# A change to a kernel

A Trainium2 kernel in Tile. Each change is traced through the code before it is run; then its result is given, and at the end why.

## The inputs

From the reference program:

~~~python
kernel_name = 'mk_cond_resid_d4_seqx_r4_20ee24'
~~~

The reference program's inputs, by name, type and shape:

~~~text
x: float32 [4, 512, 512]
cond_2048: float32 [4, 512]
L0_cond_W_emb: float32 [512, 1024]
L0_cond_b_emb: float32 [1024]
L0_cond_g_norm: float32 [512]
L0_cond_W_qkv: float32 [512, 1536]
L0_cond_g_q: float32 [32]
L0_cond_g_k: float32 [32]
L0_cond_W_out: float32 [512, 512]
L1_cond_W_ih: float32 [512, 1536]
L1_cond_W_hh: float32 [512, 1536]
L1_cond_b_ih: float32 [1536]
L1_cond_b_hh: float32 [1536]
L3_cond_b: float32 [512]
~~~

## The kernel

This version passes the check below.

~~~python
from contextlib import ExitStack
import concourse.bass as bass
import concourse.tile as tile
from concourse import mybir
from concourse.masks import make_identity
F16 = mybir.dt.float16
F32 = mybir.dt.float32
I32 = mybir.dt.int32
AF = mybir.ActivationFunctionType
ALU = mybir.AluOpType
AX = mybir.AxisListType
ENG = mybir.EngineType
B, T, D, H = 4, 512, 512, 16
P = 128
NB = T // 32
EPS = 1e-6
WS = 256.0
IWS = 1.0 / WS
KS_SCALE = 32.0
PE_SLOT = 1280
class Task:
    def __init__(self, name, deps=(), chunks=(), stages=(), acq=(), rel=(), settle=0, stage_lag=None, after=(), prio=0):
        self.name, self.deps, self.chunks, self.stages = name, list(deps), list(chunks), list(stages)
        self.acq, self.rel, self.settle = list(acq), list(rel), settle
        self.after = list(after)
        self.prio = prio
        self.ci = 0
        self.si = 0
        self.started = False
        self.pe_step = None
        self.next_stage = None
        self.done = None
        self.stage_lag = stage_lag or [1] * len(self.stages)
class Queue:
    def __init__(self, caps):
        self.free = dict(caps)
        self.pending = []
        self.step = 0
    def add(self, tasks):
        self.pending = sorted(self.pending + list(tasks), key=lambda t: t.prio)
    def _ready(self, t):
        return (all(d.done is not None and d.done <= self.step for d in t.deps)
                and all(d.started for d in t.after))
    def _start(self, t):
        if t.started:
            return True
        if not self._ready(t):
            return False
        need = {}
        for tag in t.acq:
            need[tag] = need.get(tag, 0) + 1
        if any(self.free[tag] < n for tag, n in need.items()):
            return False
        for tag in t.acq:
            self.free[tag] -= 1
        t.started = True
        return True
    def _finish_chunks(self, t):
        t.pe_step = self.step
        t.next_stage = self.step + (t.stage_lag[0] if t.stages else 0)
        if not t.stages:
            self._complete(t)
    def _complete(self, t):
        t.done = self.step + t.settle
        for tag in t.rel:
            self.free[tag] += 1
    def head(self, budget):
        left = dict(budget)
        for t in self.pending:
            if t.done is not None:
                continue
            if not t.chunks and not t.started and self._start(t):
                t.pe_step = self.step
                t.next_stage = self.step
                if not t.stages:
                    self._complete(t)
                    continue
            if t.started and t.ci >= len(t.chunks) and t.si < len(t.stages) and t.next_stage <= self.step:
                ops = t.stages[t.si]
                cost = {}
                for e, c, _ in ops:
                    cost[e] = cost.get(e, 0) + c
                if all(left.get(e, 1e9) >= c or left.get(e) == budget.get(e) for e, c in cost.items()):
                    for e, c, fn in ops:
                        if e in left:
                            left[e] -= c
                        fn()
                    t.si += 1
                    if t.si == len(t.stages):
                        self._complete(t)
                    else:
                        t.next_stage = self.step + t.stage_lag[t.si]
        self.pending = [t for t in self.pending if t.done is None]
    def pe(self, budget):
        left = budget
        for t in self.pending:
            if t.done is not None or t.ci >= len(t.chunks):
                continue
            if not self._start(t):
                continue
            while t.ci < len(t.chunks) and t.chunks[t.ci][0] <= left:
                c, fn = t.chunks[t.ci]
                fn()
                left -= c
                t.ci += 1
            if t.ci == len(t.chunks):
                self._finish_chunks(t)
        self.pending = [t for t in self.pending if t.done is None]
        return budget - left
    def flush(self, until):
        n = 0
        while not all(t.done is not None and t.done <= self.step for t in until):
            self.head({})
            self.pe(1e9)
            self.step += 1
            n += 1
            assert n < 10000, [t.name for t in until if t.done is None]
def body(ctx, tc, x, cond, W_emb, b_emb, g_norm, W_qkv, g_q, g_k, W_out, W_ih, W_hh, b_ih, b_hh, L3_b, out):
    nc = tc.nc
    PS = bass.MemoryType.PSUM
    cst = ctx.enter_context(tc.tile_pool(name="cst", bufs=1))
    drm = ctx.enter_context(tc.tile_pool(name="drm", bufs=1, space=bass.MemoryType.DRAM))
    pg = ctx.enter_context(tc.tile_pool(name="pg", bufs=1, space=PS))
    pb = ctx.enter_context(tc.tile_pool(name="pb", bufs=1, space=PS))
    X = pg.tile([P, 256], F32, name="X")
    Y = pg.tile([P, 128], F32, name="Y")
    def pm(name):
        return pb.tile([P, 512], F32, name=name, tag="m", bufs=2)
    ident = cst.tile([P, P], F32, name="ident")
    make_identity(nc, ident)
    bones = cst.tile([P, 4], F32, name="bones")
    nc.vector.tensor_reduce(bones, ident.rearrange("p (q s) -> p q s", q=4), AX.X, ALU.add)
    brow = cst.tile([P, 1], F32, name="brow")
    nc.vector.tensor_reduce(brow, ident.rearrange("p (q s) -> p q s", q=4)[:, :, 4:8], AX.XY, ALU.add)
    rows = cst.tile([34, P], F32, name="rows")
    VT = cst.tile([P, 34], F32, name="VT")
    gnT, beT, l3T = VT[:, 0:4], VT[:, 4:12], VT[:, 12:16]
    condT = VT[:, 16:32].rearrange("p (b j) -> p j b", j=4)
    gkk = cst.tile([P, 1], F32, name="gkk")
    def load_rows():
        nc.sync.dma_start(rows[16:32, :], cond.rearrange("b (j p) -> (b j) p", p=P))
        nc.sync.dma_start(rows[0:4, :], g_norm.rearrange("(j p) -> j p", p=P))
        nc.sync.dma_start(rows[4:12, :], b_emb.rearrange("(j p) -> j p", p=P))
        nc.sync.dma_start(rows[12:16, :], L3_b.rearrange("(j p) -> j p", p=P))
        for n, g in ((32, g_q), (33, g_k)):
            nc.sync.dma_start(rows[n:n + 1, :].rearrange("o (q s) -> o q s", q=4),
                              g.unsqueeze(0).unsqueeze(0).to_broadcast([1, 4, 32]))
        pvt = pm("pvt")
        nc.tensor.transpose(pvt[:, 0:34], rows, ident[0:34, 0:34])
        nc.vector.tensor_copy(VT, pvt[:, 0:34])
        nc.vector.tensor_tensor(gkk, VT[:, 32:33], VT[:, 33:34], ALU.mult)
        nc.vector.tensor_scalar(gkk, gkk, float(32.0 ** -0.5) * KS_SCALE, 1.0, ALU.mult, ALU.mult)
    AC = cst.tile([P, 4, 4], F32, name="AC")
    SC = cst.tile([P, 4, 4], F32, name="SC")
    RS = cst.tile([P, NB], F32, name="RS")
    Whi = cst.tile([P, 4, 4, 3, P], F16, name="Whi")
    Wlo = cst.tile([P, 4, 4, 3, P], F16, name="Wlo")
    V = cst.tile([P, 16, D], F32, name="V")
    bias = cst.tile([P, 3, 4, P], F32, name="bias")
    bhn = cst.tile([P, P], F32, name="bhn")
    zz = cst.tile([P, 512], F16, name="zz")
    ZT = [cst.tile([P, 2, 16, 4], F32, name=f"ZT{i}") for i in range(2)]
    D0 = [cst.tile([P, 16, 2], F32, name=f"D0{i}") for i in range(2)]
    CC = [cst.tile([P, 4, 4, 4], F16, name=f"CC{i}") for i in range(2)]
    for i in range(2):
        nc.gpsimd.memset(ZT[i], 1.0)
        nc.gpsimd.memset(ZT[i][:, :, :, 0:1], 0.0)
        nc.gpsimd.memset(D0[i], 0.0)
        nc.gpsimd.memset(CC[i], 0.0)
    nc.gpsimd.memset(zz, 0.0)
    for qq in range(4):
        nc.tensor.matmul(X[32 * qq:32 * qq + 32, :], zz[:, 0:32], zz[:, 0:256], start=True, stop=True, skip_group_check=True)
        nc.tensor.matmul(Y[32 * qq:32 * qq + 32, :], zz[:, 0:32], zz[:, 0:128], start=True, stop=True, skip_group_check=True)
    KD = drm.tile([2, 4, P, B, T], F16, name="KD")
    WD = {n: drm.tile([P, 2, 4, D], F16, name=f"WD{n}") for n in ("o", "q", "r", "z", "n")}
    GD = [drm.tile([4, B, 32, 3, P], F32, name=f"GD{i}") for i in range(NB)]
    def rsqrt(dst, v, n, pool, e):
        y = pool.tile([P, n], F32, name="nw_y", tag=f"nwy{n}", bufs=2)
        nc.vector.tensor_scalar(y.bitcast(I32), v.bitcast(I32), 1, None, ALU.logical_shift_right)
        nc.vector.tensor_scalar(y.bitcast(I32), y.bitcast(I32), -1.0, float(0x5F3759DF), ALU.mult, ALU.add)
        vh = pool.tile([P, n], F32, name="nw_v", tag=f"nwv{n}", bufs=2)
        e.tensor_scalar(vh, v, -0.5, 1.0, ALU.mult, ALU.mult)
        for it in range(3):
            t = pool.tile([P, n], F32, name="nw_t", tag=f"nwt{n}", bufs=2)
            e.tensor_tensor(t, y, y, ALU.mult)
            t2 = pool.tile([P, n], F32, name="nw_u", tag=f"nwu{n}", bufs=2)
            e.tensor_tensor(t2, t, vh, ALU.mult)
            o = dst if it == 2 else pool.tile([P, n], F32, name="nw_y", tag=f"nwy{n}", bufs=2)
            if e is nc.vector:
                e.scalar_tensor_tensor(o, t2, 1.5, y, ALU.add, ALU.mult)
            else:
                t3 = pool.tile([P, n], F32, name="nw_w", tag=f"nww{n}", bufs=2)
                e.tensor_scalar(t3, t2, 1.0, 1.5, ALU.mult, ALU.add)
                e.tensor_tensor(o, t3, y, ALU.mult)
            y = o
    EARLY = ("xT", "QS", "qh", "ql", "sq", "rv", "rq", "mx", "nb", "ls", "rqs", "nrq")
    ear = ctx.enter_context(tc.tile_pool(name="ear", bufs=1))
    def at(name, shape, dt=F32, bufs=1, tag=None):
        return (ear if name in EARLY else att).tile(shape, dt, name=name, tag=tag or name, bufs=bufs)
    def x_rows(i):
        return x[:, 32 * i:32 * i + 32, :]
    def load_x(i):
        xb = at("xb", [P, D])
        nc.sync.dma_start(xb, x_rows(i))
        return xb
    def transpose4(dst, src):
        for j in range(4):
            nc.tensor.transpose(dst[:, 128 * j:128 * j + 128], src[:, 128 * j:128 * j + 128], ident)
    def ab(t):
        return t.rearrange("p j b -> p (j b)").unsqueeze(2).to_broadcast([P, 16, 32])
    def lt(name, shape, dt=F32, bufs=1, tag=None):
        return lat.tile(shape, dt, name=name, tag=tag or name, bufs=bufs)
    KSC, WSC = {}, {}
    def load_ks(c):
        ks = lt("KS", [96, 2, B, T], F16, bufs=3)
        for part, src in ((0, 0), (1, 1), (2, 0)):
            nc.sync.dma_start(ks[32 * part:32 * part + 32],
                              KD[src, c // 2, 64 * (c % 2):64 * (c % 2) + 64].rearrange("(q d) b t -> d q b t", q=2))
        return ks
    def load_w(n):
        w = lt("WT", [P, 2, 4, D], F16, bufs=3)
        nc.sync.dma_start(w, WD[n])
        return w
    X1 = {}
    last = dict(S=[], TP=[], R=[])
    q_ = Queue(dict(m=2, s=3, O=1, P=4, PT=5, xb=1, xT=2, xn=1, QS=2, q=1, KS=3, WT=3, o=1, gi=1, x1=3, L=2))
    def block_tasks(i, first=False):
        tl = []
        s = {}
        def add(*a, pr, **k):
            t = Task(*a, prio=100 * i + pr, **k)
            tl.append(t)
            return t
        def ldx():
            s["xb"] = load_x(i)
        def mky():
            s["y"] = at("y", [P, D])
            nc.gpsimd.tensor_scalar(s["y"], s["xb"], RS[:, i:i + 1], 1.0, ALU.mult, ALU.mult)
        pre_tasks = []
        if not first:
            LX = add(f"LX{i}", pr=-72, acq=["xb", "xT"], stages=[[("DMA", 0, ldx)], [("Pool", 670, mky)]], stage_lag=[0, 2], settle=1)
        def t1a():
            s["px"] = pm("px")
            transpose4(s["px"], s["xb"])
        def t1b():
            s["py"] = pm("pyb")
            transpose4(s["py"], s["y"])
        def t1s0():
            s["xT"] = at("xT", [P, D], bufs=2)
            nc.scalar.activation(s["xT"], s["px"], AF.Copy)
        def t1s1():
            s["xn"] = at("xn", [P, D])
            nc.vector.tensor_tensor(s["xn"].rearrange("p (a t) -> p a t", t=32),
                                    s["py"].rearrange("p (a t) -> p a t", t=32), ab(AC), ALU.mult)
        def t1s2():
            xm = s["xn"]
            nc.gpsimd.tensor_tensor(xm.rearrange("p (a t) -> p a t", t=32),
                                    s["xn"].rearrange("p (a t) -> p a t", t=32), ab(SC), ALU.add)
            s["xh"] = at("xh", [P, 4, P], F16)
            s["xl"] = at("xl", [P, 4, P], F16)
            xf = s["xh"].rearrange("p j t -> p (j t)")
            nc.gpsimd.tensor_scalar(xf, xm, 1.0, 1.0, ALU.mult, ALU.mult)
            nc.gpsimd.tensor_tensor(s["xl"].rearrange("p j t -> p (j t)"), xm, xf, ALU.subtract)
        if not first:
            T1 = add(f"T1{i}", pr=-70, deps=[LX], acq=["m", "xn"], chunks=[(440, t1a)],
                     stages=[[("ACT", 480, t1s0)]], rel=["m"])
            T2 = add(f"T2{i}", pr=-69, deps=[T1], acq=["m"], chunks=[(440, t1b)],
                     stages=[[("DVE", 600, t1s1), ("Pool", 3200, t1s2)]], rel=["m", "xb"], settle=2)
        def ldw(n):
            def f():
                s["w" + n] = load_w(n)
            return f
        if not first:
            LQ = add(f"LQ{i}", pr=-68, acq=["WT"], deps=last["R"], stages=[[("DMA", 0, ldw("q"))]], settle=2)
        MMS = [(a, w, k) for a, w in ((0, 0), (1, 0), (0, 1)) for k in range(4)]
        def qch(j, part):
            def f():
                if j == 0 and part == 0:
                    s["pq"] = pm("pq")
                for n in range(4 * part, 4 * part + 4):
                        a, wi, k = MMS[n]
                        xa = s[("xh", "xl")[a]][:, k]
                        o = s["pq"][:, 128 * j:128 * j + 128]
                        if first:
                            xa, o = xa[:, :, 0:32], o.rearrange("p (b t) -> p b t", b=4)
                        nc.tensor.matmul(o, s["wq"][:, wi, k, 128 * j:128 * j + 128], xa, start=(n == 0), stop=(n == 11))
            return f
        def qs0():
            s["qh"] = at("qh", [P, 4, P], F16)
            s["sq"] = at("sq", [P, 4, P])
            f4 = s["pq"].rearrange("p (j t) -> p j t", j=4)
            nc.scalar.activation(s["qh"], f4, AF.Copy, scale=IWS)
            nc.scalar.activation(s["sq"], f4, AF.Square, scale=IWS)
        def qs1():
            s["ql"] = at("ql", [P, 4, P], F16)
            f4 = s["pq"].rearrange("p (j t) -> p j t", j=4)
            nc.vector.scalar_tensor_tensor(s["ql"], f4, IWS, s["qh"], ALU.mult, ALU.subtract)
        def qs2():
            s["QS"] = at("QS", [96, 4, 4, P], F16, bufs=2)
            for part, src in ((0, "qh"), (1, "qh"), (2, "ql")):
                for q in range(4):
                    nc.sync.dma_start(s["QS"][32 * part:32 * part + 32, :, q, :], s[src][32 * q:32 * q + 32])
        if not first:
            Q = add(f"Q{i}", pr=-67, deps=[T2, LQ], acq=["m", "q", "QS"], chunks=[(225, qch(j, u)) for j in range(4) for u in range(3)],
                    stages=[[("ACT", 960, qs0), ("DVE", 600, qs1), ("DMA", 0, qs2)]], rel=["m", "WT", "xn"])
        def rch():
            s["pr"] = pm("pr")
            for j in range(4):
                nc.tensor.matmul(s["pr"][:, 4 * j:4 * j + 4], s["sq"][:, j, :], bones, start=True, stop=True)
        def rs0():
            v = at("rv", [P, 16])
            nc.vector.tensor_scalar(v, s["pr"][:, 0:16], 1.0 / 32, EPS, ALU.mult, ALU.add)
            rq = at("rq", [P, 16])
            s["mx"] = at("mx", [P, 16], bufs=2)
            s["nb"] = at("nb", [P, 16], bufs=2)
            s["ls"] = at("ls", [P, 16], bufs=2)
            rsqrt(rq, v, 16, ear, nc.gpsimd)
            s["rqs"] = at("rqs", [P, 16], bufs=2)
            nc.gpsimd.tensor_scalar(s["rqs"], rq, 1.0 / KS_SCALE, 1.0, ALU.mult, ALU.mult)
            s["nrq"] = at("nrq", [P, 16], bufs=2)
            nc.gpsimd.tensor_scalar(s["nrq"], rq, -1.0 / KS_SCALE, 1.0, ALU.mult, ALU.mult)
        if first:
            R = Task("R0")
            R.started, R.done = True, 0
            for tag in ("xT", "QS", "L"):
                q_.free[tag] -= 1
        else:
            R = add(f"R{i}", pr=-66, deps=[Q], acq=["m", "L"], chunks=[(250, rch)], stages=[[("DVE", 240, rs0)]], rel=["m", "q"], settle=1)
        last["R"] = [R]
        s["ks"], s["PX"], s["PT"] = {}, {}, {}
        def ldk(j):
            def f():
                s["ks"][j] = load_ks(j)
            return f
        LK = {}
        STask = {}
        TPs = {}
        AVs = {}
        prev_av = None
        def sch(j, q):
            def f():
                t = pb.tile([P, 512], F32, name="ps", tag="s", bufs=3)
                s[("s", j, q)] = t
                for b in range(B):
                    nc.tensor.matmul(t[32 * b:32 * b + 32, :], s["QS"][:, j, q, 32 * b:32 * b + 32],
                                     s["ks"][2 * j + q // 2][:, q % 2, b, :], start=True, stop=True, skip_group_check=True)
            return f
        def smax(j, q):
            def f():
                h = 4 * j + q
                nc.vector.tensor_reduce(s["mx"][:, h:h + 1], s[("s", j, q)], AX.X, ALU.max)
                nc.vector.tensor_tensor(s["nb"][:, h:h + 1], s["mx"][:, h:h + 1], s["nrq"][:, h:h + 1], ALU.mult)
            return f
        def sexp(j, q):
            def f():
                h = 4 * j + q
                pe_ = at("PX", [P, D], bufs=4)
                s["PX"][h] = pe_
                nc.scalar.activation(pe_, s[("s", j, q)], AF.Exp, bias=s["nb"][:, h:h + 1], scale=s["rqs"][:, h:h + 1],
                                     accum_out=s["ls"][:, h:h + 1])
            return f
        def tpch(h):
            def f():
                s[("pt", h)] = pm("ptp")
                transpose4(s[("pt", h)], s["PX"][h])
            return f
        def tps(h):
            def f():
                s["PT"][h] = at("PT", [P, 4, P], bufs=5)
                nc.scalar.activation(s["PT"][h].rearrange("p k t -> p (k t)"), s[("pt", h)], AF.Copy)
            return f
        def avch(h, half):
            def f():
                if h == 0 and half == 0:
                    s["po"] = pb.tile([P, 512], F32, name="po", tag="O", bufs=1)
                for kt in (2 * half, 2 * half + 1):
                    for b in range(B):
                        nc.tensor.matmul(s["po"][32 * b:32 * b + 32, 32 * h:32 * h + 32],
                                         s["PT"][h][:, kt, 32 * b:32 * b + 32], V[:, 4 * b + kt, 32 * h:32 * h + 32],
                                         start=(kt == 0), stop=(kt == 3), skip_group_check=True)
            return f
        for j in range(4):
            for q in range(4):
                h = 4 * j + q
                if q % 2 == 0:
                    lk = add(f"LK{i}.{h}", pr=20 + 2 * h, acq=["KS"], stages=[[("DMA", 0, ldk(h // 2))]], settle=3)
                STask[h] = add(f"S{i}.{h}", pr=20 + 2 * h, deps=[R, lk], acq=["s", "P"], after=last["S"], chunks=[(280, sch(j, q))],
                               stages=[[("DVE", 730, smax(j, q))], [("ACT", 720, sexp(j, q))]],
                               rel=["s"] + (["KS"] if q % 2 == 1 else []))
                last["S"] = [STask[h]]
                TPs[h] = add(f"TP{i}.{h}", pr=20 + 2 * h, deps=[STask[h]], after=last["TP"], acq=["m", "PT"], chunks=[(440, tpch(h))],
                             stages=[[("ACT", 490, tps(h))]], rel=["m", "P"])
                last["TP"] = [TPs[h]]
                dep = [TPs[h]] + ([prev_av] if prev_av else [])
                AVs[h] = add(f"AV{i}.{h}", pr=20 + 2 * h, deps=dep, chunks=[(228, avch(h, 0)), (228, avch(h, 1))],
                             acq=["O"] if h == 0 else [], rel=["PT"])
                prev_av = AVs[h]
        def on():
            rl = at("rl", [P, 16])
            nc.vector.reciprocal(rl, s["ls"])
            s["o"] = at("o", [P, D])
            nc.vector.tensor_tensor(s["o"].rearrange("p (h d) -> p h d", h=16), s["po"].rearrange("p (h d) -> p h d", h=16),
                                    rl.unsqueeze(2).to_broadcast([P, 16, 32]), ALU.mult)
        ON = add(f"ON{i}", pr=60, deps=[AVs[15]], acq=["o"], stages=[[("DVE", 800, on)]], stage_lag=[1], rel=["O", "QS", "L"])
        def toch():
            s["pto"] = pm("pto")
            transpose4(s["pto"], s["o"])
        def tos():
            s["oT"] = at("oT", [P, D])
            nc.scalar.activation(s["oT"], s["pto"], AF.Copy)
            s["oh"] = at("oh", [P, 4, P], F16)
            s["ol"] = at("ol", [P, 4, P], F16)
            of = s["oh"].rearrange("p j t -> p (j t)")
            nc.gpsimd.tensor_scalar(of, s["oT"], 1.0, 1.0, ALU.mult, ALU.mult)
            nc.gpsimd.tensor_tensor(s["ol"].rearrange("p j t -> p (j t)"), s["oT"], of, ALU.subtract)
        TO = add(f"TO{i}", pr=61, deps=[ON], acq=["m"], chunks=[(440, toch)], stages=[[("ACT", 480, tos)]], rel=["m"], settle=1)
        LO = add(f"LO{i}", pr=62, acq=["WT"], deps=[AVs[8]], stages=[[("DMA", 0, ldw("o"))]], settle=2)
        def woch(j, part):
            def f():
                if j == 0 and part == 0:
                    s["pw"] = pm("pw")
                for n in range(4 * part, 4 * part + 4):
                        a, wi, k = MMS[n]
                        xa = ("oh", "ol")[a]
                        nc.tensor.matmul(s["pw"][:, 128 * j:128 * j + 128], s["wo"][:, wi, k, 128 * j:128 * j + 128],
                                         s[xa][:, k, :], start=(n == 0), stop=(n == 11))
            return f
        def wos():
            xa = s["oT"]
            nc.vector.scalar_tensor_tensor(xa, s["pw"], IWS, s["oT"], ALU.mult, ALU.add)
            X1[i] = lt("x1", [P, D], bufs=3)
            nc.gpsimd.tensor_tensor(X1[i], xa, s["xT"], ALU.add)
            s["x1h"] = at("x1h", [P, 4, P], F16)
            s["x1l"] = at("x1l", [P, 4, P], F16)
            xf = s["x1h"].rearrange("p j t -> p (j t)")
            nc.gpsimd.tensor_scalar(xf, X1[i], 1.0, 1.0, ALU.mult, ALU.mult)
            nc.gpsimd.tensor_tensor(s["x1l"].rearrange("p j t -> p (j t)"), X1[i], xf, ALU.subtract)
        WO = add(f"WO{i}", pr=63, deps=[TO, LO], acq=["m", "x1"], chunks=[(225, woch(j, u)) for j in range(4) for u in range(3)],
                 stages=[[("DVE", 600, wos)]], rel=["m", "WT", "xT", "o"], settle=2)
        gis = []
        for g, n in enumerate("rzn"):
            LG = add(f"LG{i}{n}", pr=64, acq=["WT"], deps=[AVs[12]] + (gis[-1:] if g > 1 else []),
                     stages=[[("DMA", 0, ldw(n))]], settle=2)
            def gch(g, n, part):
                def f():
                    if part == 0:
                        s["pgi" + n] = pm("pgi")
                    a, wi, k = MMS[part]
                    nc.tensor.matmul(s["pgi" + n], s[("x1h", "x1l")[a]][:, k, :], s["w" + n][:, wi, k, :],
                                     start=(part == 0), stop=(part == 11))
                return f
            def gst(g, n):
                def f():
                    gs = at("gs", [P, 4, P])
                    nc.vector.tensor_tensor(gs.rearrange("p q c -> p (q c)"), s["pgi" + n],
                                            bias[:, g].rearrange("p q c -> p (q c)"), ALU.add)
                    nc.sync.dma_start(GD[i][:, :, :, g, :].rearrange("q b t c -> (b t) q c"), gs)
                return f
            gis.append(add(f"GI{i}{n}", pr=64, deps=[WO, LG], acq=["m", "gi"], chunks=[(217, gch(g, n, p)) for p in range(12)],
                           stages=[[("DVE", 600, gst(g, n))]], rel=["m", "WT", "gi"], settle=1))
        if not first:
            return tl
        def xt(xb):
            def f():
                s["xb"] = xb
                t1a()
            return f
        def qall(w, XHL):
            def f():
                s["wq"], (s["xh"], s["xl"]) = w, XHL[0]
                for j in range(4):
                    for u in range(3):
                        qch(j, u)()
            return f
        def qst():
            qs0()
            qs1()
            qs2()
        return dict(tasks=tl, xt=xt, xts=t1s0, q=qall, qs=qst, r=rch, rs=rs0)
    bt = block_tasks(0, True)
    need = {0: bt["tasks"]}
    with ExitStack() as pre_ctx:
        pre = pre_ctx.enter_context(tc.tile_pool(name="pre", bufs=1))
        pre_ctx.enter_context(tc.manual_schedule(engines={ENG.PE, ENG.DVE, ENG.Activation, ENG.Pool, ENG.SP}))
        def pt(name, shape, dt=F32, bufs=1, tag=None):
            return pre.tile(shape, dt, name=name, tag=tag or name, bufs=bufs)
        def stage(src):
            w = pt("wst", [P, 2, D], bufs=5)
            nc.sync.dma_start(w, src)
            return w
        def rows_k(w, c0, k):
            return w[128 * k:128 * k + 128, c0:c0 + 1024].rearrange("p (g c) -> p g c", g=2)
        def rows_2k(w, c0, m):
            return w[256 * m:256 * m + 256, c0:c0 + 512].rearrange("(k p) c -> p k c", p=P)
        XS = {}
        def load_xp(i):
            XS[i] = pt("xp", [P, D], bufs=8)
            nc.sync.dma_start(XS[i], x_rows(i))
        for i in range(4):
            load_xp(i)
        WE = [stage(rows_k(W_emb, 0, 0))]
        load_rows()
        WE += [stage(rows_k(W_emb, 0, k)) for k in range(1, 4)]
        WKV = pt("WKV", [P, 2, 4, 2, D], F16)
        def scale_shift():
            pss = pb.tile([P, 512], F32, name="pss", tag="s", bufs=3)
            for c in range(8):
                for k in range(4):
                    nc.tensor.matmul(pss[:, 4 * c:4 * c + 4], WE[k][:, c // 4, 128 * (c % 4):128 * (c % 4) + 128],
                                     condT[:, k, :], start=(k == 0), stop=(k == 3))
            ss = pt("ss", [P, 8, 4])
            nc.vector.tensor_tensor(ss, pss[:, 0:32].rearrange("p (c b) -> p c b", b=4),
                                    beT.unsqueeze(2).to_broadcast([P, 8, 4]), ALU.add)
            nc.vector.scalar_tensor_tensor(AC, ss[:, 0:4, :], 1.0, gnT.unsqueeze(2).to_broadcast([P, 4, 4]),
                                           ALU.add, ALU.mult)
            nc.vector.tensor_copy(SC, ss[:, 4:8, :])
        sq_ = {}
        def x_sq(kt, c):
            if c == 0:
                sq_[kt] = pt("ssq", [P, 4], bufs=2)
            junk = pt("junk", [P, D])
            nc.scalar.activation(junk, XS[4 * kt + c], AF.Square, accum_out=sq_[kt][:, c:c + 1])
        def x_newton(kt):
            v = pt("ssv", [P, 4], bufs=2)
            nc.vector.tensor_scalar(v, sq_[kt], 1.0 / D, EPS, ALU.mult, ALU.add)
            rsqrt(RS[:, 4 * kt:4 * kt + 4], v, 4, pre, nc.vector)
        YS, PY, XN, XHL = {}, {}, {}, {}
        def x_y(i):
            YS[i] = XS[i]
            nc.scalar.activation(YS[i], XS[i], AF.Copy, scale=RS[:, i:i + 1])
        def x_t(i):
            PY[i] = pm("py")
            transpose4(PY[i], YS[i])
        def x_n(i, e):
            kt = i // 4
            if i % 4 == 0:
                XHL[kt] = (pt("XH", [P, 4, B, P], F16, bufs=2), pt("XL", [P, 4, B, P], F16, bufs=2))
            XN[i] = pt("xnp", [P, D], bufs=3)
            xn = XN[i].rearrange("p (a t) -> p a t", t=32)
            nc.vector.tensor_tensor(xn, PY[i].rearrange("p (a t) -> p a t", t=32), ab(AC), ALU.mult)
            e.tensor_tensor(xn, xn, ab(SC), ALU.add)
        def x_hl(i):
            kt, c = i // 4, i % 4
            xm4 = XN[i].rearrange("p (j b t) -> p j b t", j=4, b=4)
            XH, XL = XHL[kt]
            nc.scalar.activation(XH[:, :, :, 32 * c:32 * c + 32], xm4, AF.Copy)
            nc.gpsimd.tensor_tensor(XL[:, :, :, 32 * c:32 * c + 32], xm4, XH[:, :, :, 32 * c:32 * c + 32], ALU.subtract)
        for c in range(4):
            x_sq(0, c)
        bt["xt"](XS[0])()
        bt["xts"]()
        x_newton(0)
        W4 = [stage(rows_k(W_qkv, 512, k)) for k in range(4)]
        for i in range(4, 8):
            load_xp(i)
        def kv_split(k):
            nc.scalar.activation(WKV[:, 0, k], W4[k], AF.Copy, scale=WS)
            nc.vector.scalar_tensor_tensor(WKV[:, 1, k], W4[k], WS, WKV[:, 0, k], ALU.mult, ALU.subtract)
        for c in range(4):
            x_y(c)
        x_t(0)
        x_t(1)
        scale_shift()
        for c in range(4):
            x_n(c, nc.vector)
            if c < 2:
                x_t(c + 2)
            x_hl(c)
            kv_split(c)
        def half(n, src, c0, m):
            def f(w):
                if n == "q":
                    o = wq[:, :, 2 * m:2 * m + 2]
                else:
                    o = pt("wsp", [P, 2, 2, D], F16, bufs=2)
                nc.scalar.activation(o[:, 0], w, AF.Copy, scale=WS)
                nc.vector.scalar_tensor_tensor(o[:, 1], w, WS, o[:, 0], ALU.mult, ALU.subtract)
                return [(WD[n][:, :, 2 * m:2 * m + 2, :], o)]
            return rows_2k(src, c0, m), f
        def permuted(w, scales):
            w2 = pt("w2", [P, 2, 4, P], bufs=2)
            for u in range(2):
                nc.scalar.activation(w2[:, u].rearrange("p q (j s) -> p q j s", j=4),
                                     w[:, u].rearrange("p (j q s) -> p q j s", j=4, q=4), AF.Copy, scale=scales[u])
            return w2
        def ih(gates, k, scale):
            def f(w):
                w2 = permuted(w, (scale, scale)).rearrange("p u q c -> p u (q c)")
                o = pt("wsp", [P, 2, 2, D], F16, bufs=2)
                nc.gpsimd.tensor_scalar(o[:, 0], w2, 1.0, 1.0, ALU.mult, ALU.mult)
                nc.vector.tensor_tensor(o[:, 1], w2, o[:, 0], ALU.subtract)
                if len(gates) == 2:
                    return [(WD[g][:, :, k, :], o[:, :, u, :]) for u, g in enumerate(gates)]
                return [(WD[gates][:, :, 2 * k:2 * k + 2, :], o)]
            return (rows_k(W_ih, 0, k) if len(gates) == 2 else rows_2k(W_ih, 1024, k)), f
        def hh(g, k):
            def f(w):
                w2 = permuted(w, (WS, WS))
                if g == 0:
                    v2, hi, lo = w2.rearrange("p g q c -> p q g c"), Whi[:, k, :, 0:2, :], Wlo[:, k, :, 0:2, :]
                else:
                    v2, hi, lo = w2, Whi[:, 2 * k:2 * k + 2, :, 2, :], Wlo[:, 2 * k:2 * k + 2, :, 2, :]
                nc.gpsimd.tensor_scalar(hi, v2, 1.0, 1.0, ALU.mult, ALU.mult)
                nc.vector.tensor_tensor(lo, v2, hi, ALU.subtract)
                return []
            return (rows_k(W_hh, 0, k) if g == 0 else rows_2k(W_hh, 1024, k)), f
        def gate_bias(g):
            def f(w):
                w2 = permuted(w, (WS if g < 2 else 2 * WS, WS))
                nc.gpsimd.tensor_tensor(bias[:, g], w2[:, 0], w2[:, 1], ALU.add)
                if g == 2:
                    for qq in range(4):
                        nc.gpsimd.tensor_scalar(bhn[32 * qq:32 * qq + 32, :], w2[32 * qq:32 * qq + 32, 1, qq, :],
                                                brow[32 * qq:32 * qq + 32], 1.0, ALU.mult, ALU.mult)
                return []
            return g, f
        wq = pt("wq", [P, 2, 4, D], F16)
        later = ([half("q", W_qkv, 0, m) for m in range(2)] + [half("o", W_out, 0, m) for m in range(2)]
                 + [ih("rz", k, WS) for k in range(4)] + [ih("n", m, 2 * WS) for m in range(2)] + [gate_bias(g) for g in range(3)]
                 + [hh(0, k) for k in range(4)] + [hh(2, m) for m in range(2)])
        def later_load(n):
            src = later[n][0]
            if not isinstance(src, int):
                return stage(src)
            w = pt("wst", [P, 2, D], bufs=5)
            for u, srcv in enumerate((b_ih, b_hh)):
                nc.sync.dma_start(w[:, u], srcv[512 * src:512 * src + 512].unsqueeze(0).to_broadcast([P, 512]))
            return w
        vec = {g: [] for g in range(64)}
        tr = {g: [] for g in range(64)}
        KV4 = {}
        def proj(g):
            kt, b, v = g // 8, g % 4, (g % 8) // 4
            p = pb.tile([P, 512], F32, name="pkv", tag="s", bufs=3)
            XH, XL = XHL[kt]
            n = 0
            for k in range(4):
                for (xa, wi) in ((XH, 0), (XL, 0), (XH, 1)):
                    nc.tensor.matmul(p, xa[:, k, b, :], WKV[:, wi, k, v, :], start=(n == 0), stop=(n == 11))
                    n += 1
            return p
        def k_evac(p, kt, b):
            def f():
                if b == 0:
                    KV4[kt] = pt("kv4", [P, 4, 16], bufs=2)
                kr = pt("Kr", [P, D], bufs=4)
                KV4[kt, b] = kr
                nc.scalar.activation(kr, p, AF.Copy, scale=IWS)
                sk = pt("sk", [P, D])
                nc.gpsimd.tensor_tensor(sk, kr, kr, ALU.mult)
                KV4[kt, b, "s"] = sk
            return f
        def k_red(kt, b):
            def f():
                nc.vector.tensor_reduce(KV4[kt][:, b], KV4[kt, b, "s"].rearrange("p (h d) -> p h d", h=16), AX.X, ALU.add)
            return f
        def k_newton(kt):
            def f():
                kw = pt("kw", [P, 64], bufs=1)
                nc.vector.tensor_scalar(kw, KV4[kt].rearrange("p b h -> p (b h)"), 1.0 / 32, EPS, ALU.mult, ALU.add)
                rk = pt("rk", [P, 64], bufs=2)
                rsqrt(rk, kw, 64, pre, nc.vector)
                KV4[kt, "r"] = rk
            return f
        def k_norm(kt, b):
            def f():
                kn = pt("kn", [P, D], bufs=2)
                KV4[kt, b, "n"] = kn
                nc.vector.tensor_tensor(kn.rearrange("p (h d) -> p h d", h=16),
                                        KV4[kt, b].rearrange("p (h d) -> p h d", h=16),
                                        KV4[kt, "r"][:, 16 * b:16 * b + 16].unsqueeze(2).to_broadcast([P, 16, 32]), ALU.mult)
            return f
        def k_t(kt, b):
            def f():
                KV4[kt, b, "t"] = pm("pkt")
                transpose4(KV4[kt, b, "t"], KV4[kt, b, "n"])
            return f
        def k_out(kt, b):
            def f():
                K12 = pt("K12", [P, 2, 4, P], F16, bufs=3)
                p3 = KV4[kt, b, "t"].rearrange("p (j t) -> p j t", j=4)
                nc.scalar.activation(K12[:, 0], p3, AF.Copy, scale=gkk)
                nc.vector.scalar_tensor_tensor(K12[:, 1], p3, gkk, K12[:, 0], ALU.mult, ALU.subtract)
                KV4[kt, b, "o"] = K12
            return f
        def k_store(kt, b):
            def f():
                for part in range(2):
                    nc.sync.dma_start(KD[part, :, :, b, 128 * kt:128 * kt + 128].rearrange("j p t -> p j t"),
                                      KV4[kt, b, "o"][:, part])
            return f
        def v_evac(p, kt, b):
            def f():
                nc.scalar.activation(V[:, 4 * b + kt, :], p, AF.Copy, scale=IWS)
            return f
        def on(d, g, *fs):
            d[g].extend(fs)
        for kt in range(4):
            g0 = 8 * kt
            if kt < 3:
                i0 = 4 * kt + 4
                if kt < 2:
                    on(vec, g0 + 6, *[lambda i=i0 + 4 + c: load_xp(i) for c in range(4)])
                on(vec, g0, *[lambda kt=kt, c=c: x_sq(kt + 1, c) for c in range(4)], lambda kt=kt: x_newton(kt + 1))
                for c in range(4):
                    on(vec, g0 + 1 + c, lambda i=i0 + c: x_y(i))
                    on(tr, g0 + 1 + c, lambda i=i0 + c: x_t(i))
                    on(vec, g0 + 2 + c, lambda i=i0 + c: x_n(i, nc.gpsimd))
                    on(vec, g0 + 3 + c, lambda i=i0 + c: x_hl(i))
            for b in range(4):
                on(vec, g0 + b + 2, k_red(kt, b))
            on(vec, g0 + 5, k_newton(kt))
            on(vec, g0 + 6, *[k_norm(kt, b) for b in range(4)])
            on(tr, g0 + 6, k_t(kt, 0), k_t(kt, 1))
            on(tr, g0 + 7, k_t(kt, 2), k_t(kt, 3))
            on(vec, g0 + 7, k_out(kt, 0), k_out(kt, 1))
            on(vec, g0 + 8, k_store(kt, 0), k_store(kt, 1), k_out(kt, 2), k_out(kt, 3))
            on(vec, g0 + 9, k_store(kt, 2), k_store(kt, 3))
        on(tr, 7, bt["q"](wq, XHL))
        on(vec, 8, bt["qs"])
        on(tr, 8, bt["r"])
        on(vec, 9, bt["rs"])
        LW, ST = {}, {}
        slots = [g for g in range(2, 32) if g % 8 not in (5, 6)]
        for n in range(len(later)):
            def comp(n=n):
                ST[n] = later[n][1](LW[n])
            def store(n=n):
                for dst, o in ST[n]:
                    nc.sync.dma_start(dst, o)
            def load(n=n):
                LW[n] = later_load(n)
            on(vec, slots[n] - 2, load)
            on(vec, slots[n], comp)
            on(vec, slots[n] + 1, store)
        ev = None
        for g in range(34):
            p = proj(g) if g < 32 else None
            if ev:
                ev()
            for fn in vec[g]:
                fn()
            for fn in tr[g]:
                fn()
            ev = (v_evac if (g % 8) // 4 else k_evac)(p, g // 8, g % 4) if g < 32 else None
    att = ctx.enter_context(tc.tile_pool(name="att", bufs=1, reuse_waits="tile"))
    lat = ctx.enter_context(tc.tile_pool(name="lat", bufs=1, reuse_waits="tile"))
    def scan_constants():
        for g in G:
            nc.gpsimd.memset(g, 0.0)
            nc.gpsimd.tensor_scalar(g[:, :, 2, :], bhn.unsqueeze(1).to_broadcast([P, 4, P]), 1.0, 1.0, ALU.mult, ALU.mult)
        for tl_ in (x2b[1], x3b[1]):
            nc.gpsimd.memset(tl_, 0.0)
    G = [lt(f"G{i}", [P, 4, 3, P]) for i in range(2)]
    x2b = [lt(f"x2b{i}", [P, 16, 35]) for i in range(2)]
    x3b = [lt(f"x3b{i}", [P, 16, 35]) for i in range(2)]
    with tc.manual_schedule(engines={ENG.PE, ENG.DVE, ENG.Activation, ENG.Pool, ENG.SP}):
        scan_constants()
        q_.add(need[0])
        q_.flush(need[0])
    for i in range(1, NB):
        need[i] = block_tasks(i)
        q_.add(need[i])
    wk = ctx.enter_context(tc.tile_pool(name="wk", bufs=3))
    def load_g(c):
        g, i, t0_ = G[c % 2], c // 8, 4 * (c % 8)
        for qq in range(4):
            nc.sync.dma_start(g[32 * qq + 4:32 * qq + 8, :, 0:2, :], GD[i][qq, :, t0_:t0_ + 4, 0:2, :])
            nc.sync.dma_start(g[32 * qq + 8:32 * qq + 12, :, 2, :], GD[i][qq, :, t0_:t0_ + 4, 2, :])
    f = lambda a: a.rearrange("p a k -> p (a k)")
    def dup(v):
        return v.rearrange("p (k b) -> p k b", k=4).unsqueeze(2).to_broadcast([P, 4, 2, 4])
    def seedX(t):
        nc.scalar.activation(X.rearrange("p (g c) -> p g c", g=2), G[(t // 4) % 2][:, t % 4, 0:2, :], AF.Copy)
    def seedY(t):
        nc.scalar.activation(Y, G[(t // 4) % 2][:, t % 4, 2, :], AF.Copy)
    def prep(A, HS, t):
        Bt = wk.tile([P, 4, 4, 4], F16, name="Bt", tag="Bt")
        HH = wk.tile([P, 16], F32, name="HH", tag="HH")
        nc.vector.tensor_tensor(Bt[:, :, 0:4:3, :], dup(HS[:, :, 1]), dup(A[:, :, 1]), ALU.subtract)
        nc.scalar.activation(Bt[:, :, 1:3, :], dup(A[:, :, 1]), AF.Copy)
        nc.scalar.activation(CC[t % 2][:, :, 0:4:3, :], dup(A[:, :, 1]), AF.Copy)
        nc.gpsimd.tensor_scalar(HH, HS[:, :, 1], 0.5, 1.0, ALU.mult, ALU.mult)
        return Bt, HH
    HSB = {}
    def conv_tasks(i):
        s = {}
        a, pa = x2b[i % 2], x2b[(i + 1) % 2]
        c, pc = x3b[i % 2], x3b[(i + 1) % 2]
        def f0():
            e = nc.gpsimd
            e.tensor_scalar(a[:, :, 0:3], pa[:, :, 32:35], 1.0, 1.0, ALU.mult, ALU.mult)
            e.tensor_scalar(c[:, :, 0:3], pc[:, :, 32:35], 1.0, 1.0, ALU.mult, ALU.mult)
            e.tensor_tensor(a[:, :, 3:35], X1[i].rearrange("p (a t) -> p a t", t=32),
                            HSB[i].rearrange("p (a t) -> p a t", t=32), ALU.add)
        def taps(which, jp, ks):
            def g():
                for k in ks:
                    for j in (2 * jp, 2 * jp + 1):
                        J = slice(4 * j, 4 * j + 4)
                        if which == 0:
                            nc.vector.scalar_tensor_tensor(c[:, J, 3:35], a[:, J, k:k + 32], condT[:, j, k:k + 1],
                                                           a[:, J, 3:35] if k == 0 else c[:, J, 3:35], ALU.mult, ALU.add)
                        else:
                            x4 = s["x4"].rearrange("p (a t) -> p a t", t=32)
                            nc.vector.scalar_tensor_tensor(x4[:, J, :], c[:, J, k:k + 32], condT[:, j, k:k + 1],
                                                           x4[:, J, :], ALU.mult, ALU.add)
            return g
        def f1():
            s["x4"] = lt("x4", [P, D])
            x4 = s["x4"].rearrange("p (a t) -> p a t", t=32)
            for j in range(4):
                J = slice(4 * j, 4 * j + 4)
                nc.gpsimd.tensor_scalar(x4[:, J, :], c[:, J, 3:35], 1.0, l3T[:, j:j + 1], ALU.mult, ALU.add)
        def conv(w):
            return [[("DVE", 400, taps(w, jp, (k,)))] for jp in range(2) for k in range(4)]
        C1 = Task(f"C1{i}", prio=100 * i + 258, stages=[[("Pool", 1600, f0)]] + conv(0) + [[("Pool", 1100, f1)]] + conv(1),
                  acq=["cv"], rel=["x1"])
        def toc():
            s["px4"] = pm("px4")
            transpose4(s["px4"], s["x4"])
        def tos():
            ob = lt("ob", [P, D], tag="x4")
            nc.scalar.activation(ob, s["px4"], AF.Copy)
            nc.sync.dma_start(out[:, 32 * i:32 * i + 32, :], ob)
        TX = Task(f"TX{i}", prio=100 * i + 258, deps=[C1], acq=["m"], chunks=[(440, toc)], stages=[[("ACT", 480, tos)]], rel=["m", "cv"])
        return [C1, TX]
    q_.free["cv"] = 1
    load_g(0)
    HS = wk.tile([P, 16, 2], F32, name="HS", tag="HS")
    nc.vector.memset(HS, 0.0)
    nc.vector.tensor_copy(HS[:, :, 1].rearrange("p (j b) -> p j b", j=4), condT)
    A = wk.tile([P, 16, 2], F16, name="A", tag="A")
    nc.vector.tensor_copy(A, HS)
    seedX(0)
    seedY(0)
    with tc.manual_schedule(engines={ENG.PE, ENG.DVE, ENG.Activation, ENG.Pool, ENG.SP}):
        Bt, HH = prep(A, HS, 0)
        for t in range(T):
            i = t // 32
            zt, d0, Ct = ZT[t % 2], D0[t % 2], CC[t % 2]
            if t % 32 == 0:
                HSB[i] = lt("hsb", [P, D], bufs=2)
                if i > 0:
                    q_.add(conv_tasks(i - 1))
            if t % 4 == 0 and t + 4 < T:
                c = t // 4 + 1
                if c % 8 == 0:
                    q_.flush(need[c // 8])
                load_g(c)
            q_.head(dict(DVE=1350, ACT=1900, Pool=3300))
            def mm(dst, lhs, M, W, k, cols):
                for qq in range(4):
                    nc.tensor.matmul(dst[32 * qq:32 * qq + M, :], lhs, W[:, k, qq, cols, :], start=False, stop=True,
                                     skip_group_check=True)
            for k in range(4):
                mm(X, A[:, 4 * k:4 * k + 4, 1], 4, Wlo, k, slice(0, 2))
            for k in range(4):
                mm(X, Bt[:, k, 0:2, :].rearrange("p s b -> p (s b)"), 8, Whi, k, slice(0, 2))
            for k in range(4):
                mm(Y, Ct[:, k].rearrange("p s b -> p (s b)"), 16, Wlo, k, 2)
            for k in range(4):
                mm(Y, Bt[:, k].rearrange("p s b -> p (s b)"), 16, Whi, k, 2)
            TX = wk.tile([P, 8, 32], F32, name="TX", tag="TX", bufs=2)
            nc.vector.transpose(TX.rearrange("p a r -> p (a r)"), X)
            S = wk.tile([P, 2, 16], F32, name="S", tag="S")
            nc.vector.tensor_tensor(S.rearrange("p g (j b) -> p g j b", j=4),
                                    TX[:, :, 0:4].rearrange("p (g j) b -> p g j b", g=2),
                                    TX[:, :, 4:8].rearrange("p (g j) b -> p g j b", g=2), ALU.add)
            nc.scalar.activation(zt[:, :, :, 2], S, AF.Tanh, scale=0.5 * IWS)
            if t + 1 < T:
                seedX(t + 1)
            TY = wk.tile([P, 2, 4, 4, 4], F32, name="TY", tag="TY", bufs=2)
            nc.vector.transpose(TY.rearrange("p h j b k -> p j h k b"), Y.rearrange("p (j h k b) -> p j h k b", j=4, h=2, k=4))
            nc.vector.tensor_scalar(d0[:, :, 1], zt[:, 1, :, 2], -0.5, 0.5, ALU.mult, ALU.add)
            N = wk.tile([P, 16, 4], F32, name="N", tag="N")
            nc.vector.tensor_tensor_scan(f(N), f(zt[:, 0]), TY[:, 0].rearrange("p j b k -> p (j b k)"), 0.0, ALU.mult, ALU.add)
            D1 = wk.tile([P, 16, 2], F32, name="D1", tag="D1")
            nc.vector.scalar_tensor_tensor(D1[:, :, 1], zt[:, 1, :, 2], 1.0, HH, ALU.add, ALU.mult)
            if t + 1 < T:
                seedY(t + 1)
            nc.scalar.activation(D1[:, :, 0], N[:, :, 3], AF.Tanh, scale=0.5 * IWS)
            if q_.pe(PE_SLOT) < 220:
                warm = pm("warm")
                nc.tensor.matmul(warm[0:32, :], zz[:, 0:32], zz, start=True, stop=True)
            An = wk.tile([P, 16, 2], F16, name="A", tag="A")
            HSn = wk.tile([P, 16, 2], F32, name="HS", tag="HS")
            nc.vector.tensor_tensor_scan(f(An), f(d0), f(D1), 0.0, ALU.mult, ALU.add)
            nc.vector.tensor_tensor_scan(f(HSn), f(d0), f(D1), 0.0, ALU.mult, ALU.add)
            A, HS = An, HSn
            if t + 1 < T:
                Bt, HH = prep(A, HS, t + 1)
            nc.gpsimd.tensor_scalar(HSB[i].rearrange("p (a t) -> p a t", t=32)[:, :, t % 32], HS[:, :, 1], 1.0, 1.0,
                                    ALU.mult, ALU.mult)
            q_.step += 1
        ct = conv_tasks(NB - 1)
        q_.add(ct)
        q_.flush(ct)
_INS = ["x", "cond_2048", "L0_cond_W_emb", "L0_cond_b_emb", "L0_cond_g_norm", "L0_cond_W_qkv", "L0_cond_g_q",
        "L0_cond_g_k", "L0_cond_W_out", "L1_cond_W_ih", "L1_cond_W_hh", "L1_cond_b_ih", "L1_cond_b_hh", "L3_cond_b"]
def kernel(**inputs):
    import numpy as np
    import concourse.bacc as bacc
    from concourse.bass_utils import run_bass_kernel_spmd
    arrays = {n: np.ascontiguousarray(np.asarray(inputs[n])) for n in _INS}
    nc = bacc.Bacc("TRN2", target_bir_lowering=False, num_devices=1)
    args = [nc.dram_tensor(f"in_{n}_dram", a.shape, mybir.dt.from_np(a.dtype), kind="ExternalInput").ap()
            for n, a in arrays.items()]
    args.append(nc.dram_tensor("out_0_dram", (B, T, D), F32, kind="ExternalOutput").ap())
    with tile.TileContext(nc) as tc:
        with ExitStack() as ctx:
            body(ctx, tc, *args)
    if not nc.is_finalized():
        nc.finalize()
    r = run_bass_kernel_spmd(nc, [{f"in_{n}_dram": a for n, a in arrays.items()}], core_ids=[0])
    return r.results[0]["out_0_dram"]
~~~

## The check

Each version is built for the chip and then run in the instruction-level simulator with its race detector on. The run must end, and the outputs must be finite and agree with the reference within bounds. A version can fail by a data race, a semaphore race, a deadlock, NaN or inf, wrong values, a read of memory that it has not written, or a refusal by the build. The simulator fills memory that was never written with NaN and refuses most reads of bytes that still belong to an earlier tile. Tile gives a tile its slot at its first write; tiles of one tag take their slots in the order in which the code first writes them, while other ready work may be reordered; a deadlock over slots is found when the kernel is built.

## Change 1, to the kernel above

~~~diff
--- before.py
+++ after.py
@@ -498,19 +498,29 @@
             nc.sync.dma_start(XS[i], x_rows(i))
         for i in range(4):
             load_xp(i)
-        WE = [stage(rows_k(W_emb, 0, 0))]
-        load_rows()
-        WE += [stage(rows_k(W_emb, 0, k)) for k in range(1, 4)]
+        WE = [V[:, 2 * k:2 * k + 2, :] for k in range(4)]
+        for k in range(4):
+            nc.sync.dma_start(WE[k], rows_k(W_emb, 0, k))
+            if k == 0:
+                load_rows()
         WKV = pt("WKV", [P, 2, 4, 2, D], F16)
         def scale_shift():
             pss = pb.tile([P, 512], F32, name="pss", tag="s", bufs=3)
-            for c in range(8):
-                for k in range(4):
-                    nc.tensor.matmul(pss[:, 4 * c:4 * c + 4], WE[k][:, c // 4, 128 * (c % 4):128 * (c % 4) + 128],
-                                     condT[:, k, :], start=(k == 0), stop=(k == 3))
+            nc.tensor.matmul(pss[:, 0:256], zz[:, 0:128], zz[:, 0:256], start=True, stop=True, skip_group_check=True)
+            for k in range(4):
+                for u in range(4):
+                    nc.tensor.matmul(pss[32 * u:32 * u + 4, 0:256], condT[:, k, :],
+                                     WE[k][:, u // 2, 256 * (u % 2):256 * (u % 2) + 256],
+                                     start=False, stop=(k == 3), skip_group_check=True)
+            sr = pt("junk", [P, D])[:, 0:256]
+            nc.vector.tensor_copy(sr, pss[:, 0:256])
+            pst = pm("pst")
+            for v in range(2):
+                nc.tensor.transpose(pst[:, 128 * v:128 * v + 128], sr[:, 128 * v:128 * v + 128], ident)
             ss = pt("ss", [P, 8, 4])
-            nc.vector.tensor_tensor(ss, pss[:, 0:32].rearrange("p (c b) -> p c b", b=4),
-                                    beT.unsqueeze(2).to_broadcast([P, 8, 4]), ALU.add)
+            nc.vector.tensor_tensor(ss.rearrange("p (u v) b -> p u v b", u=4),
+                                    pst[:, 0:256].rearrange("p (v u r) -> p u v r", v=2, u=4)[:, :, :, 0:4],
+                                    beT.rearrange("p (u v) -> p u v", u=4).unsqueeze(3).to_broadcast([P, 4, 2, 4]), ALU.add)
             nc.vector.scalar_tensor_tensor(AC, ss[:, 0:4, :], 1.0, gnT.unsqueeze(2).to_broadcast([P, 4, 4]),
                                            ALU.add, ALU.mult)
             nc.vector.tensor_copy(SC, ss[:, 4:8, :])
~~~

### Trace

1. The diff, in order.
 - `WE` stops using four `stage(...)` tiles (tag `wst`, bufs=5, pool `pre`). It becomes views `V[:, 2k:2k+2, :]` of the constant tile `V`, filled by four SP DMAs, with `load_rows()` after the first.
 - `scale_shift` now clears `pss[:, 0:256]` (tag `s`) with a zero matmul. Then 16 fp32 matmuls go to `pss[32u:32u+4, 0:256]` with `start=False`.
 - `sr` is a new tile of tag `junk` (bufs=1), [P, 512] cut to 256 columns, filled by a DVE copy.
 - `pst = pm("pst")` is a new PSUM tile of tag `m`, written by two PE transposes.
 - The add into `ss` reads `pst` through a (v u r) view in place of `pss[:, 0:32]`.

2. `WE` in `V`: do the shapes match, and who else writes there? `rows_k(W_emb, 0, k)` is rows 128k..128k+127 and columns 0..1023 as [128, 2, 512]. `V[:, 2k:2k+2, :]` is [128, 2, 512]: k=0 takes rows 0-1, k=3 takes rows 6-7. The other writer is `v_evac`, `V[:, 4 * b + kt, :]`, whose first product is `proj(4)` (kt=0, b=0, row 0). It is traced in the main loop, after `scale_shift`. The matmuls that read `WE` precede it in code on the same tile `V`, so the write-after-read is a dependency that Tile records. All rows 0-15 are rewritten by 4b+kt before attention reads them. No stale weight stays, and this place is clean.

3. `wst` rotation: four fewer tiles come first. `W4` takes four of the five slots, and the loads in `vec` take the fifth and then wait for releases by `kv_split`, which is traced before the loop. Fewer holders cannot tighten that chain.

4. The clearing matmul: `zz[:, 0:128]` is F16 [128, 128] and `zz[:, 0:256]` is [128, 256], so the output is 128 partitions by 256 fp32, 1 KiB in one bank. `zz` was memset earlier. By the Trainium skill's PSUM page, `first_mm` clears the bank's bits over the written quadrants and sets them on the written columns. All four quadrants then hold 0 with bits set in columns 0..255.

5. The accumulating matmuls: lhsT is `condT[:, k, :]`, [128, 4] with step 4; rhs is 256 fp32 columns. For u=0 the output is partitions 0..3 with source columns 0..255 of the half g=0. For u=1 it is partitions 32..35 with columns 256..511. For u=3, partitions 96..99, the source is g=1, columns 256..511. `start=False` adds onto zeros with bits set, k=0 through k=3. Partitions 4..31 of each quadrant stay 0. The output starts 0/32/64/96 are legal column positions. Could the zero matmul and these collide? They are all TensorE writes over the same 128 contraction rows, hence not different row tiles, and MATMULs complete in program order. This closes.

6. `sr`: tag `junk` is last used by `x_sq(0, 3)`, an ACT write with no later reader, so the slot frees when that ends. The next `junk` is `x_sq(1, 0)` in `vec[0]`, after the transposes that read `sr`. DVE reads `pss`, which is PSUM, and writes SBUF fp32. The read columns 0..255 are all written. No fault.

7. Index check of the new view. After transposing block v, `pst[p, 128v + 32u + r]` = `sr[32u + r, 128v + p]`, which for r<4 is batch r, source column 256u + 128v + p. The chunk is c = 2u + v. `ss` viewed as (u v) gives c = 2u + v, and `beT` is split the same way. The view `"p (v u r) -> p u v r"` with r=32, cut to 0:4, gives [P, 4, 2, 4], equal to the other operands. The values would be correct.

8. Slots of tag `m`: `pm` is `pb.tile([P, 512], F32, name=name, tag="m", bufs=2)`, two slots. The first writes in code order before this place are as follows.
 - `pvt` in `load_rows`, read by `tensor_copy(VT, pvt[:, 0:34])`, traced at once: released.
 - `px` in `bt["xt"](XS[0])()`, read by `bt["xts"]()`, which is `t1s0`: released after that ACT copy.
 - `PY[0]` in `x_t(0)`.
 - `PY[1]` in `x_t(1)`.
 - then `scale_shift()` with `pst`.

9. Question: are `PY[0]` and `PY[1]` released when `pst` is first written? Their only reader is `x_n`: `nc.vector.tensor_tensor(xn, PY[i].rearrange(...), ab(AC), ALU.mult)`. The calls are `x_t(0)`, `x_t(1)`, `scale_shift()`, and only then `for c in range(4): x_n(c, nc.vector)`. So `PY[0]` holds one slot and `PY[1]` the other, both written and unread. `pst` is the third live tile of a two-slot tag.

10. Could the reader run first? `x_n(0)` reads `AC`. `AC` is written only by the `scalar_tensor_tensor` in `scale_shift`, from `ss`, and `ss` now comes from `pst`. The chain is: transposes into `pst` need a slot; a slot needs the release of `PY[0]`; that needs the multiply in `x_n(0)`; that needs `AC`; `AC` needs `ss`; `ss` needs `pst`. It closes on itself. Letting `pst` take a slot before `PY[1]` is not open either, since tiles of one tag are first written in code order and `x_t(1)` stands before `scale_shift()`. The manual schedule around this block also leaves PE in the written order.

11. Why the earlier version was free of it: `scale_shift` used only `pss`, tag `s` (bufs=3), and no `m` tile. `AC` could be made while both `PY` tiles were held. `x_t(2)` then came after `x_n(0)` inside the loop, at most two live `m` tiles. The new `pm("pst")` is the one line that breaks this count. PSUM has no unreserved bank for a third `m` slot: X 1, Y 1, m 2, s 3, O 1 make 8.

12. Weighing: the weights in `V`, the accumulation onto cleared columns, the `junk` reuse and the permuted read all hold. The slot cycle over tag `m` is met on every schedule, early in the preamble and independent of data. It is expected to be found while the kernel is built, as a deadlock over slots, before any value is computed.

Verdict before the run: it deadlocks (chance of passing: 3 in 100).

### Result

The version deadlocked.

~~~text
DeadlockException: Deadlock detected!
Tile pst_256 (needed by I-257, InstMatmult from kernel.py::519) is waiting for a slot of tag 'm' of pool 'pb' (bufs=2); all of that tag's slots are held by py_226, py_231.
Tile wst_371 (needed by I-372, InstDMACopy from kernel.py::489) is waiting for a slot of tag 'wst' (without tag= or offset=, a tile's tag is its name) of pool 'pre' (bufs=5); all of that tag's slots are held by wst_206, wst_208, wst_210, wst_212, wst_350.
If the tiles on a line above must be live at the same time, raise bufs= for their tag or give some of them another tag.
  line 920, in kernel: with tile.TileContext(nc) as tc:
~~~

## Trying a fix

Steps 9 to 11 found this: the message has pst_256 waiting for tag 'm' (bufs=2), held by py_226 and py_231. The wait of wst_371 follows, since kv_split frees the wst tiles only after x_n. pst needs a slot outside 'm'; tag 's' has free ones.

~~~diff
--- before.py
+++ after.py
@@ -515,5 +515,5 @@
             sr = pt("junk", [P, D])[:, 0:256]
             nc.vector.tensor_copy(sr, pss[:, 0:256])
-            pst = pm("pst")
+            pst = pb.tile([P, 512], F32, name="pst", tag="s", bufs=3)
             for v in range(2):
                 nc.tensor.transpose(pst[:, 128 * v:128 * v + 128], sr[:, 128 * v:128 * v + 128], ident)
~~~

With pst in tag 's', AC no longer waits for a release of PY[0]. Only pss and pst use that tag then, two of three slots, and both end before or at the add into ss, so the pkv tiles can follow; PSUM stays at 8 banks. The wst wait should clear once kv_split runs. The remaining risk is an unseen fault in the column-packed fp32 accumulation or the permuted read, which the deadlock kept from running. Chance of passing: 91 in 100.

The patched version passed the check.

The pass confirms that moving `pst` to tag `s` removes the deadlock, and that the waiting `wst` load was no separate fault. It shows nothing of a chip, where the patched version was not run. The patch cures the fault and keeps the whole change, adding no ordering edge by hand. It gives up one of the three `s` slots until the add into `ss` has read `pst`.

## Why change 1 failed

The check's text gives the rule: a tile gets its slot at its first write, and tiles of one tag are first written in code order. A new tile therefore cannot be served while every slot of its tag is held by a tile whose reader needs the new tile's result. Before the change `scale_shift` used only `pss` of tag `s`, so `AC` could be made with both `m` slots held.

On a chip. The build stops while the instructions are being ordered, so no program exists and nothing reaches a chip.

The trace in hindsight. The trace's verdict was right and reached the real cause. Steps 8 to 10 decided it: step 8 counted the `m` tiles, step 9 found both held, and step 10 closed the chain. Step 3 looked at `wst` alone and found no tightening, which holds: the patched version leaves those loads as they are and passes. That pass also supports, in the simulator, steps 2 and 4 to 7: weights kept in `V`, accumulation onto cleared columns, reuse of `junk`, and the permuted read of the transposed blocks.

To carry over. When a change adds a tile to an existing tag, list which tiles of that tag still have a use to come at that line. If they hold every slot, check that the remaining uses of at least one can finish without the new tile's result, both by data and by the written order of an engine under a manual schedule.
